# A change to a kernel

A Trainium2 kernel in raw Bass. Each change is traced through the code before it is run; then its result is given, and at the end why.

## The inputs

From the reference program:

~~~python
kernel_name = 'mk_vit_tower_cls_d2_tok_img768_r4_66144b'
~~~

The reference program's inputs, by name, type and shape:

~~~text
x: float32 [32, 3, 64, 64]
cls_tok: float32 [1, 1, 192]
L0_tok_W: float32 [192, 768]
L0_tok_b: float32 [192]
L0_attn_w_qkv: float32 [192, 576]
L0_attn_b_qkv: float32 [576]
L0_attn_w_l: float32 [12, 12]
L0_attn_b_l: float32 [12]
L0_attn_w_w: float32 [12, 12]
L0_attn_b_w: float32 [12]
L0_attn_w_proj: float32 [192, 192]
L0_attn_b_proj: float32 [192]
L0_ffn_norm_scale: float32 [192]
L0_ffn_gate_w: float32 [16, 192]
L0_ffn_gate_b: float32 [16]
L0_ffn_mlp1_w: float32 [16, 768, 192]
L0_ffn_mlp1_b: float32 [16, 768]
L0_ffn_mlp2_w: float32 [16, 192, 384]
L0_ffn_mlp2_b: float32 [16, 192]
L1_attn_Wb: float32 [192, 192]
L1_attn_bb: float32 [192]
L1_attn_Wd: float32 [192, 1]
L1_attn_bd: float32 [1]
L1_attn_Wi: float32 [192, 192]
L1_attn_bi: float32 [192]
L1_attn_gamma: float32 [192]
L1_attn_beta: float32 [192]
L1_ffn_router_w: float32 [192, 8]
L1_ffn_wi: float32 [8, 192, 768]
L1_ffn_wo: float32 [8, 768, 192]
~~~

## The kernel

This version passes the check below. Parts that the changes do not touch are left out, as marked.

~~~python
import math
from contextlib import ExitStack
import concourse.bass as bass
from concourse import mybir
F32 = mybir.dt.float32
F32R = mybir.dt.float32r
BF16 = mybir.dt.bfloat16
I32 = mybir.dt.int32
ALU = mybir.AluOpType
ACT = mybir.ActivationFunctionType
AX_X = mybir.AxisListType.X
IMAGES, PATCHES, DIM = 32, 16, 192
SEQ = PATCHES + 1
TOKENS = IMAGES * SEQ
IMG_TILE = 7
TILE = IMG_TILE * SEQ
NTILES = -(-IMAGES // IMG_TILE)
TILE_IMGS = [min(IMG_TILE, IMAGES - IMG_TILE * i) for i in range(NTILES)]
ROWS = [n * SEQ for n in TILE_IMGS]
HALF = TOKENS // 2
# ... lines 21 to 24 left out
PIXC = PIX // 128
HEADS, HDIM = 12, 16
HG = HEADS // 2
HROWS = HG * SEQ
HD = HG * HDIM
# ... lines 30 to 53 left out
PK2, PK2_COLS = layout([
    ("scale", DIM), ("gb", E0), ("b1", E0 * 6), ("ball", 7), ("gamma", DIM), ("beta", DIM), ("sel", NBLK),
    ("wall_a", 7 * NBLK), ("gate_a", E0), ("rout_a", E1), ("wall_b", 7 * NBLK), ("gate_b", E0), ("rout_b", E1)])
# ... lines 57 to 61 left out
def build(nc, xp, tokw, rows, pk1, pk2, w0, w1, out):
    ctx = ExitStack()
    with ctx:
        def sb(name, shape, dt=F32, stack=ctx):
            return stack.enter_context(nc.sbuf_tensor(name, shape, dt))
        def sem(name):
            return ctx.enter_context(nc.semaphore(name))
        pk2_sb = sb("pk2_sb", [128, PK2_COLS])
# ... lines 70 to 123 left out
        p2_hi, p2_lo = p2_hl[:, 0, :], p2_hl[:, 1, :]
# ... lines 125 to 130 left out
        xp_sb = sb("xp_sb", [128, PIXC * TOKENS], stack=early)
        tokw_sb = sb("tokw_sb", [128, PIXC + 1, DIM], stack=early)
        q_sb = sb("q_sb", [128, 2, TOKENS], stack=early)
# ... lines 134 to 141 left out
        smax = sb("smax", [128, 4, IMAGES // 2], stack=early)
        ssum = sb("ssum", [128, 4, IMAGES // 2], stack=early)
        srec = sb("srec", [128, 4, IMAGES // 2], stack=early)
        lmix = sb("lmix", [128, 2, HG * 2, SEQ], stack=early)
        wmix = sb("wmix", [128, 2, HG * 2, SEQ], stack=early)
        abd = [sb(f"abd{k}", [128, HEADS, TILE], stack=early) for k in range(3)]
        n = HEADS * TILE
        abd += [xp_sb[:, k * n:(k + 1) * n].rearrange("p (g t) -> p g t", g=HEADS) for k in range(2)]
        qd = sb("qd", [128, 2, IMAGES, HROWS], stack=early)
# ... lines 151 to 171 left out
        rmat = sb("rmat", [128, SEQ, 3, 4, IMAGES // 2], stack=scan)
        hs = sb("hs", [128, PAD_A + IMAGES // 2 + PAD_B, SEQ, 3], stack=scan)
# ... lines 174 to 198 left out
        ps = ctx.enter_context(nc.psum_tensor("ps", [128, 8, 512], F32))
        def p1(name, r=128):
            a, n = PK1[name]
            return pk1_sb[0:r, a:a + n]
        def p2(name, r=128):
            a, n = PK2[name]
            return pk2_sb[0:r, a:a + n]
        def p2_parts(name):
            (a, n), (b, _) = PK2[name + "_a"], PK2[name + "_b"]
            o = PK2["wall_a"][0]
            return [t[:, c - o:c - o + n] for t in (p2_hi, p2_lo) for c in (a, b)]
# ... lines 210 to 212 left out
        def tile_cols(i):
            return slice(TILE * i, TILE * i + ROWS[i])
        tokw_in, rows_in, pk1_in, pk2_in, ident_in = (sem(n) for n in ("tokw_in", "rows_in", "pk1_in", "pk2_in", "ident_in"))
# ... lines 216 to 220 left out
        qk_mm, q_ready, k_ready, v_mm = (sem(n) for n in ("qk_mm", "q_ready", "k_ready", "v_mm"))
        qd_ready, sc_mm, sco_ready, mixes_ready, lg_mm, lg_ready = (sem(n) for n in (
            "qd_ready", "sc_mm", "sco_ready", "mixes_ready", "lg_mm", "lg_ready"))
# ... lines 224 to 227 left out
        wq_split, p2_split, v_out, qkv_in, bv_in = (sem(n) for n in ("wq_split", "p2_split", "v_out", "qkv_in", "bv_in"))
        wq_low = sem("wq_low")
# ... lines 230 to 235 left out
        moe = [dict(raw1=[sem(f"m{k}_raw1_{j}") for j in range(2)], raw2=[sem(f"m{k}_raw2_{j}") for j in range(2)],
                    **{n: sem(f"m{k}_{n}") for n in names})
               for k, names in enumerate((
# ... lines 239 to 254 left out
        SORT_BANKS = ((0, 1, 2), (3, 4, 5))
        COUNT_BANK, PLACE_BANK = 3, 7
        UP_BANKS = (0, 1, 2, 6)
        Y_BANKS = ((4, 5), (3, 7))
        ROWS_IN = 16 * (2 + COMB_HL // E0)
        FINAL_BANKS = (0, 1, 2, 6, 3)
        ACC_BANKS = (0, 1, 2, 3)
        OUT_BANKS = (4, 5, 6, 7, 3)
        QUARTERS = (0, 2, 1, 3)
# ... lines 264 to 276 stand in the diff
        WQ_PARTS = (slice(0, DIM), slice(DIM, 2 * DIM), slice(2 * DIM, 3 * DIM))
        wq_raw = pk1_sb[:, QKV_AT].rearrange("p (c n) -> p c n", c=2)
        GATE_MAX = LIMIT / (1.0 + math.exp(-1.702 * LIMIT))
        LAYERS = [
            dict(E=E0, C=C0, W2=W2C0, dram=w0, s=moe[0]),
            dict(E=E1, C=C1, W2=W2C1, dram=w1, s=moe[1]),
        ]
        def periods(eng, n_experts, period, ahead=2):
            period(0, 0, 0, 0, True, True)
# ... lines 286 to 294 left out
        def _(sp):
            tokw_c = tokw.rearrange("p (c d) -> p c d", d=DIM)
            sp.dma_start(tokw_sb[:, 0:EMBED_FIRST, :], tokw_c[:, 0:EMBED_FIRST, :]).then_inc(tokw_in, 16)
            sp.dma_start(tokw_sb[:, EMBED_FIRST:, :], tokw_c[:, EMBED_FIRST:, :]).then_inc(xp_in[0], 16)
            for i in range(1, NTILES):
                cols = slice(PIXC * TILE * i, PIXC * (TILE * i + ROWS[i]))
                sp.dma_start(xp_sb[:, cols], xp[:, cols]).then_inc(xp_in[i], 16)
            sp.dma_start(pk1_sb[:, QKV_AT.start:QKV_TAIL.start], pk1[:, QKV_AT.start:QKV_TAIL.start]).then_inc(qkv_in, 16)
            for half in (slice(0, KB), slice(KB, 128)):
                sp.dma_start(pk1_sb[half, QKV_TAIL], pk1[0:KB, QKV_TAIL]).then_inc(qkv_in, 16)
            sp.dma_start(pk1_sb[:, QKV_AT.stop:PK1_COLS], pk1[:, QKV_AT.stop:PK1_COLS]).then_inc(pk1_in, 16)
            sp.dma_start(bv_rows[:], rows[0:1, RW["bv"][0]:RW["bv"][0] + DIM].partition_broadcast(128)).then_inc(bv_in, 16)
# ... lines 307 to 311 left out
            sp.dma_start(pk2_sb[:, 0:SPLIT2_TAIL.start], pk2[:, 0:SPLIT2_TAIL.start]).then_inc(pk2_in, 16)
            for half in (slice(0, KB), slice(KB, 128)):
                sp.dma_start(pk2_sb[half, SPLIT2_TAIL], pk2[0:KB, SPLIT2_TAIL]).then_inc(pk2_in, 16)
# ... lines 315 to 321 left out
            for n, layer in enumerate(LAYERS):
# ... lines 323 to 354 left out
        def _(act):
            a, b = TILE * EMBED_FIRST, TILE * PIXC
            act.dma_start(xp_sb[:, 0:a], xp[:, 0:a]).then_inc(tokw_in, 16)
            act.dma_start(xp_sb[:, a:b], xp[:, a:b]).then_inc(xp_in[0], 16)
# ... lines 359 to 365 left out
            def high_turned(k, i):
                act.wait_ge(tr[k]["mm"], i + 1)
                act.activation(xs[:, :, tile_cols(i)], ps[:, TURN_BANKS[k][i], 0:256].rearrange("p (c t) -> p c t", c=2)
# ... lines 369 to 387 left out
            high_wq(1)
            root(0, 3)
            high_turned(0, 1)
            high_wq(2)
            root(0, 4)
            high_turned(0, 2)
            high_turned(0, 3)
            high_turned(0, 4)
            split_w1(LAYERS[0], 0, 0, 0, False)
# ... lines 397 to 403 stand in the diff
                act.wait_ge(sc_mm, n + 1)
                act.activation(sco[0:HROWS, QUARTERS[n], :], ps[0:HROWS, SCORE_BANKS[n], 0:HALF], ACT.Copy)\
                   .then_inc(sco_ready, 1)
            def mixed_out(n):
                act.wait_ge(lg_mm, n + 1)
                at = QUARTERS[n]
                act.activation(lg[0:HROWS, at, :], ps[0:HROWS, MIXED_BANKS[n], 0:HALF], ACT.Identity,
                               bias=p1("bl")[0:HROWS, at // 2:at // 2 + 1]).then_inc(lg_ready, 1)
            def exp_scores(n):
                act.wait_ge(lg_shift, n + 1)
                act.activation(prob[0:HROWS, QUARTERS[n], :], lg[0:HROWS, QUARTERS[n], :], ACT.Exp).then_inc(exp_ready, 1)
            def spread(i):
                r, ni = ROWS[i], TILE_IMGS[i]
                act.wait_ge(mix_mm, i + 1)
                for b in range(ni):
                    ins = act.activation(abd[i][0:r, :, b * SEQ:(b + 1) * SEQ],
                                         ps[0:r, HEADS_BANKS[i], 0:HEADS * SEQ].rearrange("p (g n) -> p g n", n=SEQ),
                                         ACT.Copy, scale=p1("mask", r)[:, b:b + 1])
                ins.then_inc(abd_act, 1)
            def attended_out(i):
                act.wait_ge(tr[1]["mm"], i + 1)
                act.activation(xt[:, :, tile_cols(i)], ps[:, ATTEND_BANKS[i], 0:256].rearrange("p (c t) -> p c t", c=2)
                               [:, :, 0:ROWS[i]], ACT.Copy).then_inc(tr[1]["act"], 1)
            act.wait_ge(pk2_in, 48)
            act.activation(p2_hi, pk2_sb[:, PK2["wall_a"][0]:PK2_COLS], ACT.Copy).then_inc(p2_split, 1)
# ... lines 429 to 478 left out
            for i, r in enumerate(ROWS):
# ... lines 480 to 555 left out
            for hh in range(2):
                act.wait_ge(moe[0]["down"], 6 * E0 - 1 + hh)
                act.activation(acc[:, 0, hh * HALF:(hh + 1) * HALF], ps[:, ACC_BANKS[hh], 0:HALF], ACT.Copy).then_inc(acc_ready, 1)
# ... lines 559 to 588 left out
            def wall_out(func, dst, n, half, bias=None, scale=1.0):
                bank, a = 2 * (n // 2) + half, 64 * (n % 2)
                bias = p2("ball")[a:a + 64, n:n + 1] if bias is None else bias[a:a + 64, :]
                act.wait_ge(wall_mm, 2 * half + n // 2 + 1)
                return act.activation(dst, ps[a:a + 64, bank, 0:HALF], func, bias=bias, scale=scale)
# ... lines 594 to 608 left out
            for hh in range(2):
                wall_out(ACT.Tanh, dec[64 * hh:64 * hh + 64, :], 3, hh, half_t[:, 0:1], 0.5).then_inc(dec_ready, 1)
# ... lines 611 to 618 left out
            for hh in range(2):
                for c in range(2):
                    bank, a, o = 4 + hh, 64 * c, 64 * hh
# ... lines 622 to 665 left out
            def split_w2_half(b, n):
                s, k, c = moe[1], b % 2, slice(3 * n, 3 * n + 3)
# ... lines 668 to 718 left out
        def _(pool):
# ... lines 720 to 724 left out
            pool.iota(h[:, :, DIM + 1].bitcast(I32), [[TILE, NTILES]], base=0, channel_multiplier=1).then_inc(cleared, 1)
# ... lines 726 to 739 left out
            pool.tensor_copy(falling_in[0:TILE, 0:4, :], falling[0:TILE, 0:4, :]).then_inc(cleared, 1)
# ... lines 741 to 744 left out
            for i, r in enumerate(ROWS):
                pool.tensor_tensor(h[0:r, i, 0:DIM], h[0:r, i, 0:DIM], p1("bp", r), ALU.add).then_inc(hb_ready, 1)
            pool.wait_ge(pk2_in, 48)
            pool.tensor_scalar(half_t[:, 0:1], p2("ball")[:, 3:4], 0.5, None, ALU.mult).then_inc(half_ready, 1)
# ... lines 749 to 752 left out
            for n, (a, b) in enumerate(((1, 2), (2, 4), (4, E0))):
# ... lines 754 to 756 left out
            for i, r in enumerate(ROWS):
                pool.wait_ge(moe[0]["down"], 6 * (2 * i + 3))
                pool.tensor_tensor(h[0:r, i, 0:DIM], h[0:r, i, 0:DIM], xn[0:r, i, :], ALU.add).then_inc(hx_ready, 1)
            for i, r in enumerate(ROWS):
                pool.wait_ge(off_ready, i + 2)
                pool.tensor_scalar(rplus[0:r, i:i + 1], rstd[0:r, i:i + 1], 1.0, None, ALU.add).then_inc(plus_ready, 1)
                if i:
                    pool.wait_ge(ln[2]["xn"], 2 * i)
                    pool.tensor_tensor(h[0:ROWS[i - 1], i - 1, 0:DIM], h[0:ROWS[i - 1], i - 1, 0:DIM], p2("beta", ROWS[i - 1]),
                                       ALU.add).then_inc(base2_ready, 1)
            pool.wait_ge(ln[2]["xn"], 2 * NTILES)
            pool.tensor_tensor(h[0:ROWS[4], 4, 0:DIM], h[0:ROWS[4], 4, 0:DIM], p2("beta", ROWS[4]), ALU.add).then_inc(base2_ready, 1)
# ... lines 769 to 772 left out
            for i, r in enumerate(ROWS):
# ... lines 774 to 780 left out
            for c, m in enumerate(SORTED):
# ... lines 782 to 785 left out
        def _(dve):
# ... lines 787 to 797 left out
            def normalized(k, src, i):
# ... lines 799 to 802 left out
                dve.tensor_scalar(xn[0:r, i, :], src[0:r, i, 0:DIM], mv[0:r, i, 0:1], rstd[0:r, i:i + 1], ALU.subtract,
                                  ALU.mult).then_inc(s["xn"], 1)
            def low_turned(k, i):
                r, bank, cols = ROWS[i], TURN_BANKS[k][i], tile_cols(i)
                dve.wait_ge(tr[k]["act"], i + 1)
                dve.tensor_tensor(xa_lo[:, cols], ps[:, bank, 0:r], xs[:, 0, cols].bitcast(F32), ALU.subtract)\
                   .then_inc(tr[k]["dve"], 1)
                dve.tensor_tensor(xs[KB:128, 1, cols], ps[0:KB, bank, 128:128 + r], xs[0:KB, 1, cols].bitcast(F32),
                                  ALU.subtract).then_inc(tr[k]["dve"], 1)
# ... lines 812 to 824 left out
            def router():
# ... lines 826 to 830 left out
                def normalize(v):
                    then(dve.tensor_reduce(gsum[:], v, AX_X, ALU.add))
                    then(dve.reciprocal(grec[:], gsum[:]))
                def logits():
                    dve.wait_ge(s["mm"], NTILES)
                    bank = ps[:, GATE_BANK, 0:NTILES * 2 * E].rearrange("p (t a e) -> p t a e", a=2, e=E)
                    for tiles, m in ((slice(0, 4), TILE), (slice(4, 5), ROWS[4])):
                        mark(dve.tensor_reduce(gl[0:m, tiles, :], bank[0:m, tiles].rearrange("p t a e -> p t e a"), AX_X, ALU.add))
                    dve.wait_ge(dve_step, own[0])
                    then(dve.tensor_tensor(g, g, p2("gb").unsqueeze(1).to_broadcast(over), ALU.add))
                    then(dve.tensor_reduce(gmax[:], g, AX_X, ALU.max))
                    dve.tensor_tensor(x, g, each(gmax[:]), ALU.subtract).then_inc(s["shift"], 1)
# ... lines 843 to 850 left out
                def weights():
                    dve.wait_ge(s["exp"], 1)
                    dve.wait_ge(dve_step, own[0])
                    then(dve.scalar_tensor_tensor(c, rest[:], -1.0e38, x, ALU.is_le, ALU.mult))
                    normalize(c)
                    exact = comb_parts[:, :, COMB_EXACT:COMB_ROWS].bitcast(F32)
                    then(dve.tensor_tensor(exact, c, each(grec[:]), ALU.mult))
# ... lines 858 to 860 left out
                    dve.tensor_tensor(comb_parts[:, :, 32:32 + E0], exact, comb_parts[:, :, 0:E0].bitcast(F32), ALU.subtract)\
                       .then_inc(comb_ready, 1)
                return logits, largest, weights
            mark(dve.memset(ps[KB:128, 0:8, 128:256], 0.0))
            dve.memset(prob[96:128], 1.0).then_inc(cleared, 1)
            dve.wait_ge(cleared, CLEARED)
            def embedded(i):
                r = ROWS[i]
                dve.wait_ge(tok_mm, i + 1)
                then(dve.tensor_tensor(h[0:r, i, 0:DIM], ps[0:r, i, 0:DIM], tokw_sb[0:r, PIXC, :], ALU.add))
            def low_wq(n):
                at = WQ_PARTS[n]
# ... lines 873 to 888 stand in the diff
                                  p1(name, HROWS).unsqueeze(2).to_broadcast([HROWS, 2 * HEADS, SEQ]), delta, ALU.mult)\
# ... lines 890 to 916 stand in the diff
                x = lg[0:HROWS, at, :].rearrange("p (b m) -> p b m", m=SEQ)
                dve.wait_ge(lg_ready, n + 1)
                then(dve.tensor_reduce(smax[0:HROWS, at, :], x, AX_X, ALU.max))
                dve.tensor_tensor(x, x, smax[0:HROWS, at, :].unsqueeze(2).to_broadcast(by_image), ALU.subtract)\
                   .then_inc(lg_shift, 1)
            def normalize_probs(n):
                at = QUARTERS[n]
                y = prob[0:HROWS, at, :].rearrange("p (b m) -> p b m", m=SEQ)
                dve.wait_ge(exp_ready, n + 1)
                then(dve.tensor_reduce(ssum[0:HROWS, at, :], y, AX_X, ALU.add))
                then(dve.reciprocal(srec[0:HROWS, at, :], ssum[0:HROWS, at, :]))
                dve.tensor_tensor(y, y, srec[0:HROWS, at, :].unsqueeze(2).to_broadcast(by_image), ALU.mult)\
                   .then_inc(prob_ready, 1)
            def spread(i):
                r, ni = ROWS[i], TILE_IMGS[i]
                dve.wait_ge(mix_mm, i + 1)
                by = [r, HEADS, ni, SEQ]
                dve.tensor_tensor(abd[i][0:r, :, 0:r].rearrange("p g (b n) -> p g b n", n=SEQ),
                                  ps[0:r, HEADS_BANKS[i], 0:HEADS * SEQ].rearrange("p (g n) -> p g n", n=SEQ).unsqueeze(2)
                                  .to_broadcast(by),
                                  p1("mask", r)[:, 0:ni].unsqueeze(1).unsqueeze(3).to_broadcast(by), ALU.mult)\
                   .then_inc(abd_ready, 1)
            shift(0)
# ... lines 940 to 952 stand in the diff
                dve.wait_ge(hb_ready, i + 1)
                then(dve.tensor_tensor(h[0:r, i, 0:DIM], ps[0:r, PROJ_BANKS[i], 0:DIM], h[0:r, i, 0:DIM], ALU.add))
                row_stats(1, h, i)
                dve.wait_ge(ln[1]["mean"], i + 1)
                dve.scalar_tensor_tensor(xw[0:r, i, :], h[0:r, i, 0:DIM], mv[0:r, i, 0:1], p2("scale", r), ALU.subtract, ALU.mult)\
                   .then_inc(scaled_ready, 1)
            def rms_reciprocal(i):
                r = ROWS[i]
                dve.wait_ge(rms_sd, i + 1)
# ... lines 962 to 980 left out
            dve.tensor_scalar(b1v[:, :, C0:6], p2b[:, :, C0:6], 1.0, None, ALU.add).then_inc(b1_ready, 1)
            dve.wait_ge(ln[1]["sd"], 1)
            then(dve.reciprocal(rstd[:], sd[:]))
            dve.scalar_tensor_tensor(xn_off[:], mv[:, :, 0], -1.0, rstd[:], ALU.mult, ALU.mult).then_inc(off_ready, 1)
# ... lines 985 to 990 left out
            dve.tensor_tensor(b2_hl[64:COMB_HL, 0:DIM], b2_raw[64:COMB_HL, :], b2_hl[64:COMB_HL, 0:DIM].bitcast(F32), ALU.subtract)\
               .then_inc(ct_ready, 1)
            logits, largest, weights = router()
            def combine_out():
                dve.wait_ge(ct_mm, NTILES)
                for a, b, to in ((0, COMB_HL, comb_hl), (COMB_EXACT, COMB_ROWS, comb_t)):
                    dve.tensor_copy(to[:, 0:4 * TILE].rearrange("p (t c) -> p t c", t=4),
                                    ps[a:b, 0, :].rearrange("p (t c) -> p t c", t=4)[:, :, 0:TILE]).then_inc(ct_ready, 1)
                    dve.tensor_copy(to[:, 4 * TILE:TOKENS], ps[a:b, 1, 0:ROWS[4]]).then_inc(ct_ready, 1)
            def period0(p, k, pair, age, has_up, has_next):
                s = moe[0]
                def scaled(c, e, b, first=False):
                    dve.wait_ge(s["gact"], C0 * e + c + 1)
                    if first:
                        dve.wait_ge(bc_mm, 1)
                        g = gact[b][:, c, :].rearrange("p (a b) -> p a b", a=2)
                        dve.scalar_tensor_tensor(g, g, GATE_MAX, ps[:, 2:4, 0:HALF], ALU.min, ALU.mult).then_inc(s["scaled"], 1)
                    else:
                        dve.scalar_tensor_tensor(gact[b][:, c, :], gact[b][:, c, :], GATE_MAX, comb_bc[:, bass.ds(e, 1), :]
                                                 .rearrange("p a t -> p (a t)"), ALU.min, ALU.mult).then_inc(s["scaled"], 1)
# ... lines 1011 to 1014 left out
                def value(c, e, b):
                    dve.wait_ge(s["scaled"], C0 * e + c + 1)
                    dve.wait_ge(s["clamp"], C0 * e + c + 1)
                    dve.tensor_tensor(lin[b][:, c, :], gact[b][:, c, :], lin[b][:, c, :], ALU.mult).then_inc(s["aval"], 1)
                def low(c, e, b, old):
# ... lines 1020 to 1022 left out
                    dve.tensor_tensor(hid_lo[0][:, c, :], lin[b][:, c, :], hid_hi[0][:, c, :].bitcast(F32), ALU.subtract)\
                       .then_inc(s["hid_lo"], 1)
                def low_w1_half(n):
# ... lines 1026 to 1030 left out
                    dve.tensor_tensor(w1_lo[1 - k][:, a:a + W1C], raw1[1 - k][:, a:a + W1C],
                                      w1_hi[1 - k][:, a:a + W1C].bitcast(F32), ALU.subtract).then_inc(s["w1_lo"], 1)
                def low_w2_whole(e, b):
# ... lines 1034 to 1036 left out
                    dve.tensor_tensor(parts[:, :, DIM:256], raw[:, :, KA:DIM], parts[:, :, KA:DIM].bitcast(F32), ALU.subtract)\
                       .then_inc(s["w2_lo"], 1)
                    dve.tensor_tensor(parts[:, :, 256:384], raw[:, :, 0:KA], parts[:, :, 0:KA].bitcast(F32), ALU.subtract)\
# ... lines 1040 to 1080 left out
            for hh in range(2):
                dve.wait_ge(moe[0]["down"], 6 * E0 - 1 + hh)
                dve.tensor_copy(acc[:, 1, hh * HALF:(hh + 1) * HALF], ps[:, ACC_BANKS[2 + hh], 0:HALF]).then_inc(acc_tail, 1)
# ... lines 1084 to 1088 left out
            def summed_shift(i):
# ... lines 1090 to 1093 left out
                dve.scalar_tensor_tensor(xn_off[0:r, i:i + 1], mv[0:r, i, 0:1], -1.0, rstd[0:r, i:i + 1], ALU.mult, ALU.mult)\
# ... lines 1095 to 1110 left out
            def low_w1_of(b, n):
                s, a = moe[1], n * W1C
                dve.wait_ge(s["w1_hi"], 2 * b + n + 1)
                dve.tensor_tensor(w1_lo[b][:, a:a + W1C], raw1[b][:, a:a + W1C], w1_hi[b][:, a:a + W1C].bitcast(F32),
                                  ALU.subtract).then_inc(s["w1_lo"], 1)
# ... lines 1116 to 1118 left out
            mark(dve.memset(hs[:, PAD_A + IMAGES // 2:], 0.0))
            def bvec_out(c):
                bank, a = 2 * (c // 2) + 1, 64 * (c % 2)
                dve.wait_ge(wall_mm, 3 + c // 2)
                dve.tensor_scalar(bvec[64:128, c, :], ps[a:a + 64, bank, 0:HALF], p2("ball")[a:a + 64, c:c + 1], None, ALU.add)\
                   .then_inc(nsq_ready, 1)
            def crossed(n, c, d, sign):
                mark(dve.scalar_tensor_tensor(cross[:, n, :], bvec[:, c, :], sign, bvec[:, d, :], ALU.mult, ALU.mult))
# ... lines 1127 to 1133 left out
            mark(dve.tensor_tensor(nsq[:], bsq[:, 2, :], bsq[:, 1, :], ALU.add))
# ... lines 1135 to 1137 left out
            dve.scalar_tensor_tensor(nsq[:], nsq[:], 1e-16, bsq[:, 0, :], ALU.max, ALU.add).then_inc(nsq_ready, 1)
            crossed(1, 0, 2, 1.0)
            dve.wait_ge(norm_ready, 1)
            then(dve.tensor_scalar(turns[:], h_norm[:], 0.5 / PI, MAGIC, ALU.mult, ALU.add))
            then(dve.tensor_scalar(turns[:], turns[:], MAGIC, None, ALU.subtract))
            then(dve.scalar_tensor_tensor(half_ang[:], turns[:], -TWO_PI_HI, h_norm[:], ALU.mult, ALU.add))
            then(dve.scalar_tensor_tensor(half_ang[:], turns[:], -TWO_PI_LO, half_ang[:], ALU.mult, ALU.add))
# ... lines 1145 to 1147 left out
            then(dve.tensor_tensor(sinc[:], sin_h[:], rhalf[:], ALU.mult))
            dve.wait_ge(dec_ready, 3)
            then(dve.tensor_tensor(g_of[:], sinc[:], dec[:], ALU.mult))
            mark(dve.scalar_tensor_tensor(f_sq[:], sinc[:], 0.5, g_of[:], ALU.mult, ALU.mult))
            then(dve.scalar_tensor_tensor(cos_a[:], sin_h[:], -2.0, sin_h[:], ALU.mult, ALU.mult))
            mark(dve.scalar_tensor_tensor(cos_a[:], cos_a[:], 1.0, dec[:], ALU.add, ALU.mult))
            dve.wait_ge(sin_ready, 2)
            then(dve.tensor_tensor(g_of[:], g_of[:], cos_h[:], ALU.mult))
            by = [128, 3, HALF]
            mark(dve.tensor_tensor(fcross[:], cross[:], f_sq[:].unsqueeze(1).to_broadcast(by), ALU.mult))
            mark(dve.tensor_tensor(gvec[:], bvec[:], g_of[:].unsqueeze(1).to_broadcast(by), ALU.mult))
            then(dve.tensor_tensor(fsq[:], bsq[:], f_sq[:].unsqueeze(1).to_broadcast(by), ALU.mult))
# ... lines 1160 to 1162 left out
            mark(dve.tensor_tensor(entries[:, 0:11:5], by_image(fsq[:]), cos_a[:].rearrange("p (b t) -> p b t", t=SEQ).unsqueeze(1)
                                   .to_broadcast([128, 3, IMAGES // 2, SEQ]), ALU.add))
            for at, parts, op in ((slice(1, 3), slice(0, 2), ALU.subtract), (slice(6, 7), slice(2, 3), ALU.subtract),
                                  (slice(4, 9, 4), slice(0, 2), ALU.add), (slice(9, 10), slice(2, 3), ALU.add)):
                mark(dve.tensor_tensor(entries[:, at], by_image(fcross[:, parts, :]), by_image(gvec[:, parts, :]), op))
            QI = IMAGES // 4
# ... lines 1169 to 1175 left out
            for t in range(1, SEQ):
                for chain in range(2):
                    im = slice(chain * QI, (chain + 1) * QI)
# ... lines 1179 to 1181 left out
                    dve.tensor_tensor(turn, turn, state(t - 1, chain).unsqueeze(1).to_broadcast([128, 3, 3, QI]), ALU.mult)\
                       .then_inc(scan_step[chain], 1)
                for chain in range(2):
                    im = slice(chain * QI, (chain + 1) * QI)
                    dve.wait_ge(scan_step[chain], 2 * t - 1)
                    dve.tensor_reduce(state(t, chain), rmat[:, t, :, :, im].rearrange("p o c b -> p o b c"), AX_X, ALU.add)\
                       .then_inc(scan_step[chain], 1)
            def states_normed(i):
# ... lines 1190 to 1193 left out
                dve.scalar_tensor_tensor(xw[0:r, i, :], ps[0:r, i, 0:DIM], mv[0:r, i, 0:1], p2("gamma", r), ALU.subtract,
                                         ALU.mult).then_inc(t_ready, 1)
            def summed(i):
# ... lines 1197 to 1201 left out
                then(dve.scalar_tensor_tensor(h[0:r, i, 0:DIM], xw[0:r, i, :], rstd3[0:r, i:i + 1], h[0:r, i, 0:DIM], ALU.mult, ALU.add))
                row_stats(4, h, i)
            def shifted(i):
# ... lines 1205 to 1208 left out
                dve.scalar_tensor_tensor(xn_off[0:r, i:i + 1], mv[0:r, i, 0:1], -1.0, rstd[0:r, i:i + 1], ALU.mult, ALU.mult)\
# ... lines 1210 to 1230 left out
            for i, r in enumerate(ROWS):
                dve.wait_ge(cat_hi, i + 1)
                for to, of in ((slice(DIM, DIM + KB), slice(KA, DIM)), (slice(DIM + KB, 2 * DIM), slice(0, KA))):
                    dve.tensor_tensor(xcat[0:r, i, to], xn[0:r, i, of], xcat[0:r, i, of].bitcast(F32), ALU.subtract)\
# ... lines 1235 to 1239 left out
            bank = ps[:, 6, 0:NTILES * 2 * E1].rearrange("p (t a e) -> p t a e", a=2, e=E1)
            mark(dve.tensor_reduce(gl[0:TILE, 0:4, 0:E1], bank[0:TILE, 0:4].rearrange("p t a e -> p t e a"), AX_X, ALU.add))
            then(dve.tensor_reduce(gl[0:ROWS[4], 4:5, 0:E1], bank[0:ROWS[4], 4:5].rearrange("p t a e -> p t e a"), AX_X, ALU.add))
            then(dve.tensor_reduce(gmax[:], g, AX_X, ALU.max))
            dve.tensor_tensor(x, g, gmax[:].unsqueeze(2).to_broadcast(each), ALU.subtract).then_inc(rt[1]["shift"], 1)
            dve.wait_ge(rt[1]["shift"], 1)
            then(dve.scalar_tensor_tensor(v, x, 0.0, falling[:], ALU.is_ge, ALU.mult))
# ... lines 1247 to 1252 left out
            of_hot = ps[0:TILE, PLACE_BANK, 0:E1 * NTILES].rearrange("p (e t) -> p t e", e=E1)
            then(dve.tensor_tensor(v[0:TILE], of_hot, hot[0:TILE].rearrange("p e t -> p t e"), ALU.mult))
            then(dve.tensor_reduce(place[0:TILE], v[0:TILE], AX_X, ALU.add))
            for half in range(2):
                for i, r in enumerate(ROWS):
                    cols = slice(half * HALF, (half + 1) * HALF)
# ... lines 1259 to 1262 left out
            dve.tensor_copy(place_i[0:TILE], place[0:TILE]).then_inc(row_ready, 1)
# ... lines 1264 to 1266 left out
            def low_w2_half(b, n):
                s, k, c = moe[1], b % 2, slice(3 * n, 3 * n + 3)
# ... lines 1269 to 1271 left out
                dve.tensor_tensor(parts[:, :, DIM:256], raw[:, :, KA:DIM], parts[:, :, KA:DIM].bitcast(F32), ALU.subtract)\
                   .then_inc(s["w2_lo"], 1)
                dve.tensor_tensor(parts[:, :, 256:384], raw[:, :, 0:KA], parts[:, :, 0:KA].bitcast(F32), ALU.subtract)\
# ... lines 1275 to 1280 left out
            def overflow():
# ... lines 1282 to 1284 left out
                then(dve.tensor_tensor(more, ends[:, 1:E1 + 1], ends[:, 0:E1], ALU.subtract))
                then(dve.tensor_scalar(by, ends[:, 1:E1 + 1], float(TOKENS + HALF), None, ALU.subtract))
                then(dve.scalar_tensor_tensor(to, more, float(HALF), by, ALU.is_gt, ALU.mult))
                then(dve.scalar_tensor_tensor(which, more, float(HALF), at_row[0:1, 0:E1], ALU.is_gt, ALU.mult))
                then(dve.tensor_reduce(more[:, 0:1], to, AX_X, ALU.add))
                then(dve.tensor_reduce(by[:, 0:1], which, AX_X, ALU.add))
                then(dve.tensor_scalar(offs[:, E1:E1 + 1], more[:, 0:1], float(TOKENS), None, ALU.add))
                dve.tensor_copy(offs[:, E1 + 1:E1 + 2], by[:, 0:1]).then_inc(offs_ready, 1)
            def probability():
                dve.wait_ge(rt[1]["exp"], 1)
                then(dve.tensor_reduce(gsum[:], comb[:, :, 0:E1], AX_X, ALU.add))
                dve.reciprocal(h[:, :, DIM], gsum[:]).then_inc(row_ready, 1)
            def low(b, j):
                s, n, k = moe[1], C1 * b + j, b % 2
                cols = slice(j * HALF, (j + 1) * HALF)
# ... lines 1300 to 1302 left out
                dve.scalar_tensor_tensor(hid_lo[k][:].rearrange("p c t -> p (c t)")[:, cols], ps[:, UP_BANKS[n % 4], 0:HALF], 0.0,
                                         hid_hi[k][:].rearrange("p c t -> p (c t)")[:, cols].bitcast(F32), ALU.max, ALU.subtract)\
# ... lines 1305 to 1312 left out
            def low_w1_half(b, n):
# ... lines 1314 to 1316 left out
                dve.tensor_tensor(w1_lo[k][:, a:a + W1C], raw1[k][:, a:a + W1C], w1_hi[k][:, a:a + W1C].bitcast(F32),
                                  ALU.subtract).then_inc(s["w1_lo"], 1)
# ... lines 1319 to 1344 left out
            for c, m in enumerate(SORTED):
                dve.wait_ge(ot_mm, NTILES + c + 1)
                dve.scalar_tensor_tensor(o_sb[0:m, c, :], ps[0:m, FINAL_BANKS[c], 0:DIM], hsrt[0:m, c, DIM:DIM + 1],
                                         hsrt[0:m, c, 0:DIM], ALU.mult, ALU.add).then_inc(o_ready, 1)
        @block.tensor
        def _(pe):
            def turned(k, src, i):
                r, b = ROWS[i], TURN_BANKS[k][i]
# ... lines 1353 to 1360 left out
            def group(dst, pairs):
                for n, (a, b) in enumerate(pairs):
                    ins = pe.matmul(dst, a, b, start=(n == 0), stop=(n == len(pairs) - 1), skip_group_check=True)
                return ins
            def embed(i):
                r, a = ROWS[i], PIXC * TILE * i
                if i == 0:
                    pe.wait_ge(tokw_in, 32)
                else:
                    pe.wait_ge(xp_in[i], 16)
                for c in range(PIXC):
                    if i == 0 and c == EMBED_FIRST:
                        pe.wait_ge(xp_in[0], 32)
# ... lines 1374 to 1379 stand in the diff
            embed(2)
            pe.wait_ge(ident_in, 16)
            norm_turned(0, 0, 0)
            embed(3)
# ... lines 1384 to 1390 stand in the diff
            def by_halves(dsts, parts):
                for n, (w, x) in enumerate(parts):
                    for hh in range(2):
                        ins = pe.matmul(dsts[hh], w, x[:, hh * HALF:(hh + 1) * HALF], start=(n == 0), stop=(n == len(parts) - 1),
                                        skip_group_check=True)
                return ins
            def query_key(n, hh):
                w0_ = (n % 2) * DIM + (n // 2) * HD
                w = slice(w0_, w0_ + HD)
                return group(ps[0:HD, 2 * n + hh, 0:HALF], [(p, x[:, hh * HALF:(hh + 1) * HALF]) for p, x in products(
                    wq_hi[:, 0, w], wq_hi[:, 1, w], wq_lo[:, 0, w], wq_lo[:, 1, w])])
# ... lines 1402 to 1429 stand in the diff
                    ins = pe.matmul(ps[0:HROWS, SCORE_BANKS[n], b * SEQ:(b + wide) * SEQ], qd[0:HD, hf, img, :],
                                    k_sb[0:HD, hf, img * SEQ:(img + wide) * SEQ], start=True, stop=True, skip_group_check=True)
                ins.then_inc(sc_mm, 1)
            def mix_scores(n):
# ... lines 1434 to 1440 stand in the diff
            scores(0)
            scores(1)
            scores(2)
            mix_scores(0)
            mix_scores(1)
            scores(3)
            def mix(i):
                r = ROWS[i]
                pe.wait_ge(prob_ready, 2 if i < 2 else 4)
                pairs = []
                for hf, K in ((0, HROWS + 1), (1, HROWS)):
                    both = prob[0:K, 2 * hf:2 * hf + 2, :].rearrange("p a b -> p (a b)")
                    pairs.append((both[:, tile_cols(i)], wmix[0:K, hf].rearrange("p g n -> p (g n)")))
# ... lines 1454 to 1459 stand in the diff
                    pe.wait_ge(abd_act, (1, 2, 0, 3)[i])
                for q in range(HEADS // 2):
                    at, c = 32 * (q % 4), 128 * (q // 4)
                    ins = group(ps[at:at + 32, ATTEND_BANKS[i], c:c + r],
                                [(v_pad[0:r, i, g, :], abd[i][0:r, g, 0:r]) for g in (2 * q, 2 * q + 1)])
                ins.then_inc(tr[1]["mm"], 1)
            def project(i):
                r = ROWS[i]
                pe.wait_ge(tr[1]["act"], i + 1)
                group(ps[0:r, PROJ_BANKS[i], 0:DIM], [
                    (xt[0:KA, 0, tile_cols(i)], p1("wp_a")),
                    (xt[0:KB, 1, tile_cols(i)], p1("wp_b", KB))]).then_inc(proj_mm, 1)
            def rms_turned(i):
                pe.wait_ge(t_ready, i + 1)
                turned(2, xw, i)
            pe.wait_ge(mixes_ready, 2)
            pe.wait_ge(rows_in, ROWS_IN)
            pe.wait_ge(cleared, CLEARED)
            mix_scores(2)
# ... lines 1479 to 1484 stand in the diff
            mix(4)
            attend(1)
            project(0)
            attend(2)
            project(1)
            attend(3)
            project(2)
            attend(4)
            project(3)
            def gate(i):
                pe.wait_ge(tr[2]["act"], i + 1)
                pe.wait_ge(tr[2]["dve"], 2 * i + 2)
                if i == 0:
                    pe.wait_ge(p2_split, 2)
                route("gate", E0, GATE_BANK, rt[0]["mm"], i)
            def route(name, n, bank, done, i):
                at_a, at_b = (PK2[name + part][0] - PK2["wall_a"][0] for part in ("_a", "_b"))
                both_a, both_b = (p2_hl[:, :, a:a + n] for a in (at_a, at_b))
                r = ROWS[i]
                to, cols = ps[0:r, bank, 2 * n * i:2 * n * i + 2 * n], tile_cols(i)
                pe.matmul(to.rearrange("p (a n) -> p a n", a=2), xa_hi[:, cols], both_a, start=True, stop=False,
                          skip_group_check=True)
                pe.matmul(to.rearrange("p (a n) -> p a n", a=2), xb_hl[:, cols], both_b, start=False, stop=False,
                          skip_group_check=True)
                pe.matmul(to[:, 0:n], xa_lo[:, cols], p2_hi[:, at_a:at_a + n], start=False, stop=True, skip_group_check=True)\
                  .then_inc(done, 1)
            def w1_products(hi, lo, col):
                a, b = slice(col, col + 128), slice(W1C + col, W1C + col + 128)
                return products(hi[:, a], hi[:, b], lo[:, a], lo[:, b])
            def open_half(j, hh):
                col = (j // 2 + C0 * (j % 2)) * 128
                cols = slice(hh * HALF, (hh + 1) * HALF)
                return group(ps[:, 4 + 2 * (j % 2) + hh, 0:HALF],
                             [(w, x[:, cols]) for w, x in w1_products(w1_hi[0], w1_lo[0], col)])
            def up0(p, k, j, age):
# ... lines 1520 to 1525 left out
                col = (j // 2 + C0 * (j % 2)) * 128
                by_halves([ps[:, 4 + 2 * (j % 2) + hh, 0:HALF] for hh in range(2)], w1_products(w1_hi[k], w1_lo[k], col))\
                    .then_inc(s["up"], 1)
            def down0(e, k, j, last):
                s, c, hh = moe[0], j // 2, j % 2
                cols = slice(hh * HALF, (hh + 1) * HALF)
# ... lines 1532 to 1537 left out
                pe.matmul(ps[:, ACC_BANKS[hh], 0:HALF], main, hi, start=False, stop=False, skip_group_check=True)
                pe.wait_ge(s["w2_lo"], 2 * e + 2)
                pe.matmul(ps[:, ACC_BANKS[hh], 0:HALF], low, hi, start=False, stop=False, skip_group_check=True)
                pe.matmul(ps[:, ACC_BANKS[2 + hh], 0:HALF], tail, hi, start=False, stop=False, skip_group_check=True)
                pe.wait_ge(s["hid_lo"], C0 * e + c + 1)
                pe.matmul(ps[:, ACC_BANKS[hh], 0:HALF], main, lo, start=False, stop=end, skip_group_check=True)
                pe.matmul(ps[:, ACC_BANKS[2 + hh], 0:HALF], tail, lo, start=False, stop=end, skip_group_check=True)\
                  .then_inc(s["down"], 1)
            def combine_rows():
                pe.wait_ge(comb_ready, 1)
                for i, r in enumerate(ROWS):
                    b, c = (0, 128 * i) if i < 4 else (1, 0)
                    pe.transpose(ps[0:COMB_ROWS, b, c:c + r], comb_parts[0:r, i, :].bitcast(F32), ident[0:r, 0:r]).then_inc(ct_mm, 1)
            def broadcast_first():
                pe.wait_ge(ct_ready, 6)
                for hh in range(2):
                    ins = pe.matmul(ps[:, 2 + hh, 0:HALF], first_hl[:], comb_hl[:, hh * HALF:(hh + 1) * HALF], start=True,
                                    stop=True, skip_group_check=True)
                ins.then_inc(bc_mm, 1)
            def bias_sums(n):
                for hh in range(2):
                    pe.matmul(ps[:, ACC_BANKS[2 * n + hh], 0:HALF], b2_hl[:, 128 * n:128 * n + 128],
                              comb_hl[:, hh * HALF:(hh + 1) * HALF], start=True, stop=False, skip_group_check=True)
# ... lines 1561 to 1597 left out
            def residual(i):
                r = ROWS[i]
                pe.matmul(ps[0:r, OUT_BANKS[i], 0:DIM], ident[0:r, 0:r], h[0:r, i, 0:DIM], start=True, stop=False,
                          skip_group_check=True)
            def summed_turned(i):
# ... lines 1603 to 1605 left out
                pe.matmul(at[:, 0:KA], acc[:, 0, tile_cols(i)], ident[:], start=False, stop=False, skip_group_check=True)
                pe.matmul(at[:, KA:DIM], acc[:, 1, tile_cols(i)], p2("sel"), start=False, stop=True, skip_group_check=True)\
# ... lines 1608 to 1630 left out
            def wall(n, hh):
                w = slice(2 * n * NBLK, min(2 * n + 2, 7) * NBLK)
                m = 128 if n < 3 else 64
                return group(ps[0:m, 2 * n + hh, 0:HALF], [(p, x[:, hh * HALF:(hh + 1) * HALF]) for p, x in products(
# ... lines 1635 to 1650 left out
            def states_turned(i):
                r, a, b = ROWS[i], tile_cols(i).start, tile_cols(i).stop
                for c in range(3):
# ... lines 1654 to 1658 left out
                    else:
                        ins = pe.matmul(to, of_token[0:64, at0 + a:at0 + b, c], ident[0:64, 0:64], start=(c == 0), stop=False,
                                        skip_group_check=True)
                if a < HALF < b:
                    ins.then_inc(ht_first, 1)
                    pe.wait_ge(ht_first, 1)
                    for c in range(3):
                        ins = pe.matmul(ps[0:r, i, c:DIM:3], of_token[64:128, at0 + a - HALF:at0 + b - HALF, c],
                                        ident[64:128, 64:128], start=False, stop=(c == 2), skip_group_check=True)
# ... lines 1668 to 1681 left out
            flat = hot[0:TILE].rearrange("p e t -> p (e t)")
            pe.wait_ge(hot_ready, 1)
            pe.matmul(ps[0:slots, COUNT_BANK, 0:128], flat, all_ones[0:TILE, :], start=True, stop=True, skip_group_check=True)\
              .then_inc(count_mm, 1)
            pe.matmul(ps[0:128, PLACE_BANK, 0:slots], later[0:TILE, :], flat, start=True, stop=False, skip_group_check=True)
            pe.wait_ge(count_out, 1)
            pe.matmul(ps[0:128, PLACE_BANK, 0:slots], counts[:], later[0:slots, 0:slots], start=False, stop=True,
                      skip_group_check=True).then_inc(place_mm, 1)
            def sort(half):
                for i, r in enumerate(ROWS):
# ... lines 1692 to 1694 left out
                    for c in range(3):
                        ins = pe.matmul(ps[:, SORT_BANKS[half][c], 0:HALF], xcat[0:r, i, 128 * c:128 * c + 128],
                                        pick[0:r, i, half * HALF:(half + 1) * HALF], start=(i == 0), stop=(i == NTILES - 1),
                                        skip_group_check=True)
# ... lines 1699 to 1710 left out
            def down1(b, c):
# ... lines 1712 to 1728 left out
                pe.matmul(tail_at, tail, lo, start=False, stop=end, skip_group_check=True).then_inc(s["down"], 1)
# ... lines 1730 to 1756 left out
def lay_out(a):
# ... lines 1758 to 1801 left out
    wall_a, wall_b = ab(wall)
# ... lines 1803 to 1811 left out
    def expert_blocks(first, second):
        E, C = first.shape[0], second.shape[1] // 128
# ... lines 1814 to 1834 left out
~~~

## The check

Each version is built for the chip and then run in the instruction-level simulator with its race detector on. The run must end, and the outputs must be finite and agree with the reference within bounds. A version can fail by a data race, a semaphore race, a deadlock, NaN or inf, wrong values, a read of memory that it has not written, or a refusal by the build. The simulator fills memory that was never written with NaN and refuses most reads of bytes that still belong to an earlier tile.

## Change 1, to the kernel above

~~~diff
--- before.py
+++ after.py
@@ -264,13 +264,16 @@
         CLEARED = 14
         GATE_BANK = 0
         EMBED_FIRST = 3
+        SPARE_BANK = 7
         WIDE = 6
-        SCORE_BANKS = (5, 6, 7, 0)
-        MIXED_BANKS = (1, 2, 3, 4)
-        HEADS_BANKS = (5, 6, 7, 3, 4)
-        ATTEND_BANKS = (0, 1, 2, 3, 4)
-        PROJ_BANKS = (5, 6, 7, 0, 1)
-        TURN_BANKS = {0: (0, 1, 2, 3, 4), 2: (2, 3, 4, 5, 7), 3: (0, 2, 1, 4, 5), 4: (5, 6, 7, 0, 1)}
+        SCORE_BANKS = (0, 2, 3, 1)
+        MIXED_BANKS = (4, 6, 5, 7)
+        HEADS_BANKS = (4, 6, 3, 5, 7)
+        VALUE_AT = ((0, 0), (0, DIM), (1, 0), (1, DIM), (2, 0))
+        VALUE_READ = (2, 4, 5, 5, 5)
+        ATTEND_BANKS = (0, 1, 2, 5, 7)
+        PROJ_BANKS = (6, 4, 3, 0, 1)
+        TURN_BANKS = {0: (0, 1, 2, 3, 4), 2: (2, 6, 4, 3, 7), 3: (0, 2, 1, 4, 5), 4: (5, 6, 7, 0, 1)}
         QKV_AT = slice(PK1["wqkv_a"][0], PK1["wqkv_b"][0] + 3 * DIM)
         QKV_TAIL = slice(PK1["wqkv_b"][0], QKV_AT.stop)
         SPLIT2_TAIL = slice(PK2["wall_b"][0], PK2_COLS)
@@ -397,7 +400,7 @@
             split_w1(LAYERS[0], 1, 1, 0, False)
             act.wait_ge(pk1_in, 16)
             for c in range(2):
-                act.wait_ge(qk_mm, 2 * c + 2)
+                act.wait_ge(qk_mm, 5 + c)
                 act.activation(k_sb[0:HD, c, :].rearrange("p (a b) -> p a b", a=2), ps[0:HD, 4 * c + 2:4 * c + 4, 0:HALF],
                                ACT.Identity, bias=p1("bqk")[0:HD, 2 + c:3 + c]).then_inc(k_ready, 1)
             def scores_out(n):
@@ -873,16 +876,20 @@
                 dve.wait_ge(wq_split, n + 1)
                 dve.tensor_tensor(wq_lo[:, :, at], wq_raw[:, :, at], wq_hi[:, :, at].bitcast(F32), ALU.subtract).then_inc(wq_low, 1)
             layer_norm(0, 0, h, embedded, lambda n: low_wq(n) if n < 2 else None)
-            low_wq(2)
             dve.wait_ge(pk1_in, 16)
-            for c in range(2):
-                dve.wait_ge(qk_mm, 2 * c + 1)
-                dve.tensor_scalar(q_sb[0:HD, c, :].rearrange("p (a b) -> p a b", a=2), ps[0:HD, 4 * c:4 * c + 2, 0:HALF],
-                                  p1("bqk")[0:HD, c:c + 1], HDIM ** -0.5, ALU.add, ALU.mult).then_inc(q_ready, 1)
-                dve.wait_ge(q_ready, c + 1)
+            def queries(n):
+                c, ih = QUARTERS[n] // 2, QUARTERS[n] % 2
+                imgs = slice(ih * (IMAGES // 2), (ih + 1) * (IMAGES // 2))
+                q = q_sb[0:HD, c, ih * HALF:(ih + 1) * HALF]
+                dve.wait_ge(qk_mm, (1, 3, 7, 8)[n])
+                dve.tensor_scalar(q, ps[0:HD, 4 * c + ih, 0:HALF], p1("bqk")[0:HD, c:c + 1], HDIM ** -0.5, ALU.add, ALU.mult)\
+                   .then_inc(q_ready, 1)
+                dve.wait_ge(q_ready, n + 1)
                 for g in range(HG):
-                    dve.tensor_scalar(qd[0:HD, c, :, g * SEQ:(g + 1) * SEQ], q_sb[0:HD, c, :].rearrange("p (b n) -> p b n", n=SEQ),
+                    dve.tensor_scalar(qd[0:HD, c, imgs, g * SEQ:(g + 1) * SEQ], q.rearrange("p (b n) -> p b n", n=SEQ),
                                       p1("head")[0:HD, g:g + 1], None, ALU.mult).then_inc(qd_ready, 1)
+            for n in range(4):
+                queries(n)
             delta = p1("delta", HROWS).unsqueeze(1).to_broadcast([HROWS, 2 * HEADS, SEQ])
             def spread_mix(mix, name):
                 dve.tensor_tensor(mix[0:HROWS].rearrange("p a g n -> p (a g) n"),
@@ -890,27 +897,22 @@
                    .then_inc(mixes_ready, 1)
             def value_out(i):
                 r = ROWS[i]
-                dve.wait_ge(v_mm, i + 1)
+                bank, col = VALUE_AT[i]
+                dve.wait_ge(v_mm, (2, 2, 4, 4, 5)[i])
                 dve.tensor_tensor(v_pad[0:r, i].rearrange("p (q o) (k d) -> p q (o k) d", o=2, k=2)[:, :, 0:4:3, :],
-                                  ps[0:r, i, 0:DIM].rearrange("p (q o d) -> p q o d", o=2, d=HDIM),
+                                  ps[0:r, bank, col:col + DIM].rearrange("p (q o d) -> p q o d", o=2, d=HDIM),
                                   bv_rows[0:r, :].rearrange("p (q o d) -> p q o d", o=2, d=HDIM), ALU.add).then_inc(v_out, 1)
             def low_w1_first(e, n):
                 s, a = moe[0], n * W1C
                 dve.wait_ge(s["w1_hi"], 2 * e + n + 1)
                 dve.tensor_tensor(w1_lo[e][:, a:a + W1C], raw1[e][:, a:a + W1C], w1_hi[e][:, a:a + W1C].bitcast(F32),
                                   ALU.subtract).then_inc(s["w1_lo"], 1)
-            dve.wait_ge(bv_in, 16)
-            for i in range(NTILES):
-                value_out(i)
             spread_mix(lmix, "wl")
             low_w1_first(0, 0)
             low_w1_first(0, 1)
             spread_mix(wmix, "ww")
             low_w1_first(1, 0)
-            low_w1_first(1, 1)
-            dve.wait_ge(p2_split, 1)
-            dve.tensor_tensor(p2_lo, pk2_sb[:, PK2["wall_a"][0]:PK2_COLS], p2_hi.bitcast(F32), ALU.subtract)\
-               .then_inc(p2_split, 1)
+            low_wq(2)
             by_image = [HROWS, IMAGES // 2, SEQ]
             def shift(n):
                 at = QUARTERS[n]
@@ -940,13 +942,20 @@
             shift(1)
             normalize_probs(0)
             normalize_probs(1)
+            low_w1_first(1, 1)
             shift(2)
             shift(3)
             normalize_probs(2)
             normalize_probs(3)
+            dve.wait_ge(bv_in, 16)
+            for i in range(NTILES):
+                value_out(i)
             spread(2)
+            dve.wait_ge(pk2_in, 48)
+            dve.wait_ge(p2_split, 1)
+            dve.tensor_tensor(p2_lo, pk2_sb[:, PK2["wall_a"][0]:PK2_COLS], p2_hi.bitcast(F32), ALU.subtract)\
+               .then_inc(p2_split, 1)
             spread(4)
-            dve.wait_ge(pk2_in, 48)
             def attended(i):
                 r = ROWS[i]
                 dve.wait_ge(proj_mm, i + 1)
@@ -1374,6 +1383,10 @@
                     ins = pe.matmul(ps[0:r, i, 0:DIM], xp_sb[:, a + c * r:a + (c + 1) * r], tokw_sb[:, c, :], start=(c == 0),
                                     stop=(c == PIXC - 1), skip_group_check=True)
                 ins.then_inc(tok_mm, 1)
+            def embed_again(n):
+                for c in range(n):
+                    pe.matmul(ps[0:TILE, SPARE_BANK, 0:DIM], xp_sb[:, c * TILE:(c + 1) * TILE], tokw_sb[:, c, :], start=True, stop=True,
+                              skip_group_check=True)
             pe.wait_ge(dve_step, 1)
             embed(0)
             embed(1)
@@ -1384,7 +1397,9 @@
             norm_turned(0, 0, 1)
             embed(4)
             norm_turned(0, 0, 2)
+            embed_again(4)
             norm_turned(0, 0, 3)
+            embed_again(2)
             norm_turned(0, 0, 4)
             def products(hi_a, hi_b, lo_a, lo_b):
                 return [(hi_a, xa_hi), (hi_b, xb_hl), (hi_a, xa_lo), (lo_a, xa_hi), (lo_b, xb_hl)]
@@ -1402,28 +1417,19 @@
             pe.wait_ge(tr[0]["act"], 3)
             pe.wait_ge(tr[0]["dve"], 6)
             pe.wait_ge(wq_low, 2)
-            query_key(0, 0)
-            query_key(1, 0)
+            for n in range(4):
+                query_key(n, 0).then_inc(qk_mm, 1)
             x_split(0)
-            query_key(0, 1).then_inc(qk_mm, 1)
-            query_key(1, 1).then_inc(qk_mm, 1)
-            for n in (2, 3):
-                query_key(n, 0)
+            for n in (1, 3, 0, 2):
                 query_key(n, 1).then_inc(qk_mm, 1)
-            pe.wait_ge(wq_low, 3)
-            for i, r in enumerate(ROWS):
-                pe.wait_ge(q_ready, (1, 1, 1, 1, 2)[i])
-                pe.wait_ge(k_ready, (0, 0, 1, 1, 1)[i]) if i >= 2 else None
-                w = slice(2 * DIM, 3 * DIM)
-                group(ps[0:r, i, 0:DIM], [(x[:, tile_cols(i)], v) for v, x in products(
+            def values(i):
+                r, w, (bank, col) = ROWS[i], slice(2 * DIM, 3 * DIM), VALUE_AT[i]
+                group(ps[0:r, bank, col:col + DIM], [(x[:, tile_cols(i)], v) for v, x in products(
                     wq_hi[:, 0, w], wq_hi[:, 1, w], wq_lo[:, 0, w], wq_lo[:, 1, w])]).then_inc(v_mm, 1)
-            pe.wait_ge(k_ready, 2)
-            pe.wait_ge(q_ready, 2)
             def scores(n):
                 hf, ih = QUARTERS[n] // 2, QUARTERS[n] % 2
-                pe.wait_ge(qd_ready, (hf + 1) * HG)
-                if n == 3:
-                    pe.wait_ge(v_out, 1)
+                pe.wait_ge(qd_ready, (n + 1) * HG)
+                pe.wait_ge(k_ready, hf + 1)
                 for b in range(IMAGES // 2):
                     img = ih * (IMAGES // 2) + b
                     wide = min(WIDE, IMAGES - img)
@@ -1434,7 +1440,6 @@
                 gh, ih = QUARTERS[n] // 2, QUARTERS[n] % 2
                 pe.wait_ge(mixes_ready, 1)
                 pe.wait_ge(sco_ready, 2 * ih + 2)
-                pe.wait_ge(v_out, NTILES)
                 group(ps[0:HROWS, MIXED_BANKS[n], 0:HALF], [
                     (lmix[0:HROWS, hf, gh * HG:(gh + 1) * HG].rearrange("p g n -> p (g n)"), sco[0:HROWS, 2 * hf + ih, :])
                     for hf in range(2)]).then_inc(lg_mm, 1)
@@ -1454,6 +1459,7 @@
                 group(ps[0:r, HEADS_BANKS[i], 0:HEADS * SEQ], pairs).then_inc(mix_mm, 1)
             def attend(i):
                 r = ROWS[i]
+                pe.wait_ge(v_out, VALUE_READ[i])
                 if i in (2, 4):
                     pe.wait_ge(abd_ready, i // 2)
                 else:
@@ -1479,6 +1485,9 @@
             mix_scores(3)
             mix(0)
             mix(1)
+            pe.wait_ge(wq_low, 3)
+            for i in range(NTILES):
+                values(i)
             mix(2)
             attend(0)
             mix(3)
~~~

### Trace

1. The hunks in order.
- Constants: new SPARE_BANK 7, VALUE_AT (banks 0, 1, 2) and VALUE_READ; new SCORE, MIXED, HEADS, ATTEND and PROJ banks; row 2 of TURN_BANKS changes, row 0 stays (0, 1, 2, 3, 4).
- ScalarE: the k copy waits for `qk_mm` 5 + c.
- VectorE: `low_wq(2)` moves later; queries go by quarter, with `qk_mm` targets (1, 3, 7, 8).
- VectorE: `value_out` takes VALUE_AT and `v_mm` (2, 2, 4, 4, 5); values, `low_w1_first(1, 1)` and the `p2_lo` split move later.
- TensorE: `embed_again` writes bank 7.
- TensorE: `query_key` is reordered around `x_split(0)`; `values(i)` moves after `mix(1)`; the `q_ready`, `k_ready` and `v_out` waits change.
- `attend` gains a `v_out` wait.

2. `qk_mm` numbering. `query_key(n, hh)` writes bank 2n + hh. The first loop gives banks 0, 2, 4, 6 with counts 1 to 4; the second, n in (1, 3, 0, 2), gives banks 3, 7, 1, 5 with counts 5 to 8. ScalarE c=0 reads banks 2 and 3 at count 5, and c=1 reads 6 and 7 at count 6: both are complete. Queries n=0..3 have QUARTERS 0, 2, 1, 3, hence banks 0, 4, 1, 5 at counts 1, 3, 7, 8. Every target names its producer.

3. `qd` parts. Each query issues HG = 6 increments, so `(n + 1) * HG` is 6, 12, 18, 24. Quarter n fills `imgs` of half ih and group c, which is what `scores(n)` reads. `k_ready` hf + 1 covers the k group. These agree.

4. `embed_again`. It reads tile 0 of `xp_sb` and `tokw_sb`, loaded before `embed(0)`. Bank 7's earlier writer is the memset, covered by `pe.wait_ge(dve_step, 1)`. Its next writer is `query_key(3, 1)` on the same engine, and the PSUM page of the Trainium skill says matmuls complete in program order. No reader exists between them; the result is discarded.

5. Does `query_key` overwrite a bank still being read? Before the first query, TensorE has issued `norm_turned(0, 0, 4)`, whose turn goes to `TURN_BANKS[0][4]` = bank 4. ScalarE reads it in `high_turned(0, 4)` (`ps[:, TURN_BANKS[k][i], 0:256]`), and VectorE reads it in `low_turned(0, 4)` (`ps[:, bank, 0:r]` and `ps[0:KB, bank, 128:128 + r]`). Those reads raise `tr[0]["act"]` to 5 and `tr[0]["dve"]` to 10.

6. The waits before the new first loop are `tr[0]["act"]` 3, `tr[0]["dve"]` 6 and `wq_low` 2. They cover tiles 0, 1, 2, hence turn banks 0, 1, 2. The old code used only banks 0 and 2 there, then called `x_split(0)`, then bank 4. Now `query_key(2, 0)` writes `ps[0:HD, 4, 0:272]` before `x_split(0)`. Partitions 0:96 and columns 0:256 overlap the tile 4 turn.

7. Can `wq_low` 2 supply the missing order? It is raised by `low_wq(0)` and `low_wq(1)`, called from `layer_norm` through `lambda n: low_wq(n) if n < 2 else None`. The body of `layer_norm` is left out. The callback takes an index and acts on its first two values, and ScalarE issues `high_wq(1)` before `root(0, 3)`, so those calls fit early tiles and not a point after `low_turned(0, 4)`. TensorE's own order helps no more: the turn being written does not show that either reader has read it. Nothing printed orders the tile 4 reads before this write. `query_key(3, 0)` goes to bank 6, which no turn uses.

8. The hazard is a write after read on bank 4, between TensorE and both ScalarE and VectorE, in the same quadrants. The PSUM page states that such accesses by different engines at once collide and are not arbitrated. The two groups ahead of it give the readers time, but time is no order for a race detector.

9. Later banks. Scores go to 0, 2, 3, 1: bank 0 is freed by query 0 (`qd_ready` 6), banks 2 and 3 by `k_ready`, bank 1 by query 2 (`qd_ready` 24 at n = 3). Mixed goes to 4, 6, 5, 7: queries 1 and 3 and the second k copy finished before `scores(3)`; `mix_scores(0)` on bank 4 and `mix_scores(1)` on bank 6 come after `scores(2)`, whose `qd_ready` 18 covers bank 4 and whose predecessor waited `k_ready` 2. These close.

10. Values. They enter banks 0, 1, 2 after `mix_scores(2)` waited `sco_ready` 4, so all score reads are done. Pairs share a bank at columns 0 and 192, up to 384 of 512, and each pair's reader waits for both writes (2, 2, 4, 4, 5). `attend(0)` writes bank 0 after `v_out` 2, `attend(1)` bank 1 after 4, `attend(2)` bank 2 after 5. `wq_low` 3 precedes `values`.

11. Deadlock check. VectorE reaches `value_out` after `normalize_probs(3)`, which needs `mix_scores(3)`; TensorE issues that before `mix(0)`. `mix(0)` and `mix(1)` need `prob_ready` 2, and `values` needs `low_wq(2)`, issued before the shifts. No cycle appears.

12. Heads and projections. `mix(2)` uses bank 3, whose score read is done. `attend(3)` on bank 5 waits `abd_act` 3, and `attend(4)` on bank 7 waits `abd_ready` 2, after those head reads. Projections use 6, 4, 3, 0, 1: the first three follow their head spreads, and the last two follow `attended_out` of tiles 0 and 1 through `tr[1]["act"]`. The order of later turns is partly left out.

13. Weighing. Counts, value banks and attention banks hold up. The fault is bank 4: the query of the second group, first half, moved ahead of `x_split(0)` with waits covering only tiles 0 to 2. Its presence depends on left-out bodies not hiding an order, which looks unlikely. The forecast is a data race.

Verdict before the run: it fails with a data race (chance of passing: 21 in 100).

### Result

The version failed with a data race.

~~~text
PsumBankConflict: PSUM bank conflict (core 0): PE WRITE(ps) and the earlier Activation READ(ps) both use PSUM bank 4, partitions 0-31, and nothing orders them: the earlier instruction is Activation instruction #16 and engine PE is only synchronized with Activation instructions through #14.
Prior Instruction I-228 : ACT Activation wait:S[tr0_mm]>=5 out=[dt.float32r@xs_set+476:[[1088, 128], [544, 2], [1, 68]]] in=[dt.float32@ps_set+2048:[[4096, 128], [128, 2], [1, 68]], 0, 1, 0] func=ActivationFunctionType.Copy  update:S[tr0_act]++1
Current Instruction I-2807 :  PE Matmult out=[dt.float32@ps_set+2048:[[4096, 96], [1, 272]]] in=[dt.float32r@xs_set:[[1088, 128], [1, 272]], dt.float32r@wq_hi_set+96:[[1152, 128], [1, 96]]] start_tensor_calc=True stop_tensor_calc=False tile_size=(128, 128) tile_position=(0, 0) 
~~~

## Trying a fix

Steps 5 to 8 found it: ScalarE's read of bank 4 raises `tr0_act` to 5, while `query_key(2, 0)` writes bank 4 behind `tr[0]["act"]` 3. Moving that one group behind `x_split(0)`, as before the change, restores the order; query 1 must then await `qk_mm` 4.

~~~diff
--- before.py
+++ after.py
@@ -882,5 +882,5 @@
                 imgs = slice(ih * (IMAGES // 2), (ih + 1) * (IMAGES // 2))
                 q = q_sb[0:HD, c, ih * HALF:(ih + 1) * HALF]
-                dve.wait_ge(qk_mm, (1, 3, 7, 8)[n])
+                dve.wait_ge(qk_mm, (1, 4, 7, 8)[n])
                 dve.tensor_scalar(q, ps[0:HD, 4 * c + ih, 0:HALF], p1("bqk")[0:HD, c:c + 1], HDIM ** -0.5, ALU.add, ALU.mult)\
                    .then_inc(q_ready, 1)
@@ -1418,7 +1418,8 @@
             pe.wait_ge(tr[0]["dve"], 6)
             pe.wait_ge(wq_low, 2)
-            for n in range(4):
+            for n in (0, 1, 3):
                 query_key(n, 0).then_inc(qk_mm, 1)
             x_split(0)
+            query_key(2, 0).then_inc(qk_mm, 1)
             for n in (1, 3, 0, 2):
                 query_key(n, 1).then_inc(qk_mm, 1)
~~~

The old program wrote banks 1, 3 and 4 after `x_split(0)` with no other wait between, so that call very likely carries the order. The counts become 1, 2, 3 for banks 0, 2, 6 and 4 for bank 4; counts 5 to 8 stay, so both k copies and the other queries keep their targets. Bank 6 holds no turn. The remaining risk is a second fault hidden by this one in left-out lines, since the later bank moves were never reached. Chance of passing: 85 in 100.

The patched version passed the check.

The run confirms that the bank 4 order was the reported fault and that no other stops the check; the patched version was not run on a chip. The patch cures it and gives up `query_key(2, 0)` ahead of `x_split(0)`. The body of `x_split` is left out, but `x_split(0)` is all that stands on TensorE between `query_key(3, 0)` and the moved `query_key(2, 0)`, so the passing run bears out that this call carries the order. Moving the fifth entry of row 0 to bank 5, which `query_key` first writes after `x_split(0)`, is another possible fix, untested.

## Why change 1 failed

The rule that decides the case is in the message and the PSUM page of the Trainium skill: two engines on one bank and quadrant must be ordered. Before the change, `query_key` wrote only banks 0 and 2 ahead of `x_split(0)` and every other bank, 4 included, behind it; the wait itself is likely in the left-out body of `x_split`. The page says hardware does not arbitrate, so on a chip an overlap of the two raises an error and can give wrong data (not run).

The trace in hindsight. Step 6 decided it and step 8 named the pair. One phrase in step 6 is too wide: "columns 0:256 overlap the tile 4 turn". Tile 4 has 4 · 17 = 68 rows, so the ScalarE read covers only columns 0:68 and 128:196. Step 7 rested on the left-out `layer_norm` body; the result settles that doubt for ScalarE. Its "bank 6, which no turn uses" holds for k = 0 but not for every k, since rows 2 and 4 of `TURN_BANKS` list 6; those turns come later and do not touch this case. The VectorE half of step 8 is not named by the message, but it is likely too, as `tr[0]["dve"]` 6 covers three tiles. Step 4 is inexact in "loaded before `embed(0)`": `embed(0)` itself waits `xp_in[0]` 32 at c = 3, so chunk 3, which `embed_again(4)` reads, is certain only after that wait; the order still holds. The bank moves of steps 9 to 12 stand in the patched version, which passed.

To carry over. When PSUM writes are hoisted above a wait, check every bank the hoisted loop reaches, not only the first: the last access to it by each other engine in the quadrants written must still be ordered before the write.
